# A change to a kernel

A Trainium2 kernel in raw Bass. Each change is traced through the code before it is run; then its result is given, and at the end why.

## The inputs

From the reference program:

~~~python
kernel_name = 'mk_seq_postln_d1_jaxref_r8_8a362b'
~~~

The reference program's inputs, by name, type and shape:

~~~text
L0_attn_x: float32 [16, 512, 128]
L0_attn_Wq: float32 [128, 128]
L0_attn_bq: float32 [128]
L0_attn_Wk: float32 [128, 128]
L0_attn_bk: float32 [128]
L0_attn_Wv: float32 [128, 128]
L0_attn_bv: float32 [128]
L0_attn_Wo: float32 [128, 128]
L0_attn_bo: float32 [128]
L0_attn_Wks: float32 [128]
L0_attn_bks: float32 []
L0_ffn_gate_w: float32 [8, 128]
L0_ffn_w1: float32 [8, 128, 128]
L0_ffn_w2: float32 [8, 128, 128]
L0_ffn_w3: float32 [8, 128, 128]
L0_ffn_w1s: float32 [1, 128, 128]
L0_ffn_w2s: float32 [1, 128, 128]
L0_ffn_w3s: float32 [1, 128, 128]
~~~

## The kernel

This version passes the check below. Parts that the changes do not touch are left out, as marked.

~~~python
from contextlib import ExitStack
import numpy as np
import concourse.bass as bass
from concourse import mybir
ALU = mybir.AluOpType
ACT = mybir.ActivationFunctionType
F32 = mybir.dt.float32
BF16 = mybir.dt.bfloat16
AX_X = mybir.AxisListType.X
P = 128
B, T, C = 16, 512, 128
HEADS = 16
HS = C // HEADS
KEEP = 64
QB = 64
NBLK = T // QB
NCAND = NBLK - 1
EXPERTS = 8
NE = EXPERTS + 1
HIDDEN = 128
TILES = T // P
SCALE = 1.0 / HS ** 0.5
EPS = 1e-5
MASKED = -1e30
KVS = 2 * C + 1
PAIRS = HEADS // 2
GRP = 4
SHARED = EXPERTS
ORDER = [SHARED] + list(range(EXPERTS))
CONST_PARTS = [("ident", P), ("seen", P), ("future", P), ("future0", P), ("before", P),
# ... lines 31 to 47 left out
def post_ln_layer(nc, x, x_t, wq_t, bq, w_kvs, b_kvs, wo_t, bo, gate_t, w1, w3, w2, consts, out):
    gate_dram = nc.dram_tensor("gate_dram", (2, EXPERTS, T), F32, kind="Internal").ap()
    with ExitStack() as ctx:
        def sb(name, shape, dt=F32):
            return ctx.enter_context(nc.sbuf_tensor(name, shape, dt))
        def bank(name):
            return ctx.enter_context(nc.psum_tensor(name, [P, 512], F32))
        def sem(name):
            return ctx.enter_context(nc.semaphore(name))
# ... lines 57 to 71 left out
        bias_all = sb("bias_all", [P, KVS])
        bias_new = sb("bias_new", [P, KVS])
        wo_sb = sb("wo_sb", [P, C])
        wo2 = sb("wo2", [P, 2, C])
        bo_sb = sb("bo_sb", [P, C])
        gate_w = sb("gate_w", [P, EXPERTS])
        w1_sb = sb("w1_sb", [P, NE, HIDDEN])
        w3_sb = sb("w3_sb", [P, NE, HIDDEN])
        w2_sb = sb("w2_sb", [P, NE, C])
        xt_sb = sb("xt_sb", [P, 2, T])
        xn_sb = sb("xn_sb", [P, 2, TILES, C])
        q_sb = sb("q_sb", [P, 2, T])
        qb_sb = sb("qb_sb", [P, 2, T], BF16)
        qbd = sb("qbd", [P, NBLK, HEADS, QB])
# ... lines 86 to 99 left out
        z1 = sb("z1", [P, TILES, C])
        stats = sb("stats", [P, TILES, 6])
        mv = sb("mv", [P, TILES, 2])
        rstd = sb("rstd", [P, TILES])
        eps = sb("eps", [P, TILES])
        var = sb("var", [P, TILES])
        var2 = sb("var2", [P, TILES])
        minus_half = sb("minus_half", [P, TILES])
        x1 = sb("x1", [P, 2, TILES, C])
        x1t = sb("x1t", [P, 2, T])
        lmax = sb("lmax", [P, TILES])
        lsub = sb("lsub", [P, TILES, EXPERTS])
        lexp = sb("lexp", [P, TILES, EXPERTS])
# ... lines 113 to 115 left out
        better = sb("better", [P, TILES, EXPERTS, EXPERTS])
        equal = sb("equal", [P, TILES, EXPERTS, EXPERTS])
        rank8 = sb("rank8", [P, TILES, EXPERTS])
        gate = sb("gate", [P, TILES, EXPERTS])
        gate_rows = sb("gate_rows", [EXPERTS, T])
        gate_b = sb("gate_b", [P, EXPERTS, T])
        xe = sb("xe", [P, 2, T])
        tanh_g = sb("tanh_g", [P, T])
        gated = sb("gated", [P, T])
        hid = sb("hid", [P, 2, T])
        z2 = sb("z2", [P, TILES, C])
        stats2 = sb("stats2", [P, TILES, 6])
        mv2 = sb("mv2", [P, TILES, 2])
        rstd2 = sb("rstd2", [P, TILES])
        y_sb = sb("y_sb", [P, 2, TILES, C])
        bank_a = bank("bank_a")
        bank_b = bank("bank_b")
        bank_kv = bank("bank_kv")
        bank_o = bank("bank_o")
        bank_m = bank("bank_m")
        bank_g = bank("bank_g")
        bank_u = bank("bank_u")
        bank_f = bank("bank_f")
        weights_in = sem("weights_in")
        xt_in = [sem("xt_in0"), sem("xt_in1")]
        xn_in = [sem("xn_in0"), sem("xn_in1")]
        qbd_in = [sem("qbd_in0"), sem("qbd_in1")]
        gate_out = sem("gate_out")
        gate_in = sem("gate_in")
        y_out = [sem("y_out0"), sem("y_out1")]
        tables_ready = sem("tables_ready")
        zeroed = sem("zeroed")
        half_set = sem("half_set")
        ones_zeroed = sem("ones_zeroed")
        q_done = sem("q_done")
        kv_done = sem("kv_done")
        tp_done = sem("tp_done")
        count_done = sem("count_done")
        a_done = sem("a_done")
# ... lines 155 to 157 left out
        x1t_done = sem("x1t_done")
        logit_done = sem("logit_done")
        gatet_done = sem("gatet_done")
        g_done = sem("g_done")
        u_done = sem("u_done")
# ... lines 163 to 165 left out
        kt_ready = sem("kt_ready")
        exp_done = sem("exp_done")
        x1t_ready = sem("x1t_ready")
        lexp_ready = sem("lexp_ready")
        gate_rows_ready = sem("gate_rows_ready")
        tanh_done = sem("tanh_done")
        kvs_ready = sem("kvs_ready")
        ties_done = sem("ties_done")
        beats_ready = sem("beats_ready")
        perm_ready = sem("perm_ready")
        mask_ready = sem("mask_ready")
        max_ready = sem("max_ready")
        weighted = sem("weighted")
# ... lines 179 to 181 left out
        stats_done = sem("stats_done")
        mv_ready = sem("mv_ready")
        x1_ready = sem("x1_ready")
        gate_step = sem("gate_step")
        lsub_ready = sem("lsub_ready")
        gate_ready = sem("gate_ready")
        xe_ready = sem("xe_ready")
        gated_done = sem("gated_done")
        hid_ready = sem("hid_ready")
        z2_ready = sem("z2_ready")
        stats2_done = sem("stats2_done")
        mv2_ready = sem("mv2_ready")
        waited = sem("waited")
        y_ready = sem("y_ready")
        res_ready = sem("res_ready")
        var_done = sem("var_done")
        rstd_ready = sem("rstd_ready")
        var2_done = sem("var2_done")
        rstd2_ready = sem("rstd2_ready")
        N_WEIGHTS = 12
        N_MASKED = 2 * NBLK
        PART = NBLK // 2
        QBD_DMAS = 2 * HEADS
        def wait(eng, s, count):
            if not (isinstance(count, int) and count <= 0):
                eng.wait_ge(s, count)
        class Seq:
            def __init__(self, n, half, d=0):
                self.n, self.half = n + (half + d) // 2, (half + d) % 2
                self.b = 2 * self.n + self.half
        LOOP_FROM, LOOP_TO = 2, B - 2
        def steps(eng, step):
            def peeled(b):
                step(b // 2, b % 2, lambda d: 0 <= b + d < B)
            for b in range(LOOP_FROM):
                peeled(b)
            with eng.Fori(0, (LOOP_TO - LOOP_FROM) // 2) as i:
                for half in range(2):
                    step(i + LOOP_FROM // 2, half, lambda d: True)
            for b in range(LOOP_TO, B + 2):
                peeled(b)
        block = ctx.enter_context(nc.Block())
        @block.sync
        def _(sp):
            loads = [(table[:], consts), (wq_sb[:], wq_t), (bq_sb[:], bq), (wkvs_sb[:], w_kvs),
                     (bias_all[:], b_kvs.to_broadcast([P, KVS])),
                     (bias_new[KEEP:P, :], b_kvs.to_broadcast([P - KEEP, KVS])),
                     (wo_sb[:], wo_t), (bo_sb[:], bo.to_broadcast([P, C])), (gate_w[:], gate_t),
                     (w1_sb[:], w1), (w3_sb[:], w3), (w2_sb[:], w2)]
            def load_xt(s):
                sp.dma_start(xt_sb[:, s.half, :], x_t[s.b]).then_inc(xt_in[s.half], 16)
            def load_xn(s):
                sp.dma_start(xn_sb[:, s.half, :, :],
                             x[s.b].rearrange("(t p) c -> p t c", p=P)).then_inc(xn_in[s.half], 16)
            def hold(s, count):
                wait(sp, s, count)
                sp.sem_inc(waited, 1)
            def spread_queries(s, part):
                blocks = slice(part * PART, (part + 1) * PART)
                for src, dst in ((q_sb, qbd), (qb_sb, qbd_bf)):
                    for h in range(HEADS):
                        rows = slice(h * HS, (h + 1) * HS)
                        sp.dma_start(dst[rows, blocks, h, :],
                                     src[rows, s.half, :].rearrange("p (k q) -> p k q", q=QB)[:, blocks, :]
                                     ).then_inc(qbd_in[part], 16)
            load_xt(Seq(0, 0))
            for dst, src in loads:
                sp.dma_start(dst, src).then_inc(weights_in, 16)
            load_xn(Seq(0, 0))
            sp.wait_ge(zeroed, 2)
            sp.wait_ge(q_ready, 1)
            spread_queries(Seq(0, 0), 0)
            def step(n, half, has):
                now, nxt, prev, prev2 = Seq(n, half), Seq(n, half, 1), Seq(n, half, -1), Seq(n, half, -2)
                if has(0):
                    hold(b_done, N_MASKED * now.b)
                    spread_queries(now, 1)
                if has(1):
                    hold(kv_done, NCAND * now.b)
                    load_xt(nxt)
                    hold(z1_ready, TILES * now.b)
                    load_xn(nxt)
                    hold(q_ready, nxt.b + 1)
                    hold(b_done, N_MASKED * now.b + NBLK)
                    spread_queries(nxt, 0)
                if has(-1):
                    hold(gate_rows_ready, prev.b + 1)
                    sp.dma_start(gate_dram[prev.half], gate_rows[:]).then_inc(gate_out, 16)
                    hold(gate_out, 16 * prev.b + 16)
                    hold(xe_ready, EXPERTS * prev.b)
                    sp.dma_start(gate_b[:].rearrange("p e t -> p (e t)"),
                                 gate_dram[prev.half].rearrange("e t -> (e t)").partition_broadcast(P)
                                 ).then_inc(gate_in, 16)
                if has(-2):
                    hold(y_ready, prev2.b + 1)
                    sp.dma_start(out[prev2.b].rearrange("(t p) c -> p t c", p=P),
                                 y_sb[:, prev2.half, :, :]).then_inc(y_out[prev2.half], 16)
            steps(sp, step)
            for half in range(2):
                sp.wait_ge(y_out[half], 16 * (B // 2))
        @block.gpsimd
        def _(pool):
            pool.memset(qbd[:], 0.0).then_inc(zeroed, 1)
            pool.memset(minus_half[:], -0.5).then_inc(half_set, 1)
            pool.memset(eps[:], EPS).then_inc(half_set, 1)
            pool.wait_ge(half_set, 2)
            pool.wait_ge(weights_in, 16 * N_WEIGHTS)
            def step(n, half, has):
                now, prev, prev2 = Seq(n, half), Seq(n, half, -1), Seq(n, half, -2)
                if has(0):
                    pool.wait_ge(xn_in[now.half], 16 * now.n + 16)
                    pool.tensor_tensor(xn_sb[:, now.half], xn_sb[:, now.half],
                                       bo_sb[:].unsqueeze(1).to_broadcast([P, TILES, C]),
                                       ALU.add).then_inc(res_ready, 1)
                if has(-1):
                    pool.wait_ge(mv_ready, prev.b + 1)
                    pool.tensor_tensor(var[:], mv[:, :, 1], eps[:], ALU.add).then_inc(var_done, 1)
                    pool.wait_ge(var_done, prev.b + 1)
                    pool.tensor_tensor(rstd[:], var[:], minus_half[:], ALU.pow).then_inc(rstd_ready, 1)
                if has(-2):
                    pool.wait_ge(mv2_ready, prev2.b + 1)
                    pool.tensor_tensor(var2[:], mv2[:, :, 1], eps[:], ALU.add).then_inc(var2_done, 1)
                    pool.wait_ge(var2_done, prev2.b + 1)
                    pool.tensor_tensor(rstd2[:], var2[:], minus_half[:], ALU.pow).then_inc(rstd2_ready, 1)
            steps(pool, step)
        @block.tensor
        def _(pe):
            def mm(out_, lhs, rhs, start=True, stop=True):
                return pe.matmul(out_, lhs, rhs, start=start, stop=stop, skip_group_check=True)
            m_reader = [None]
            def use_bank_m(reader, count_after):
                if m_reader[0]:
                    pe.wait_ge(*m_reader[0])
                m_reader[0] = (reader, count_after)
            def queries(s):
                pe.wait_ge(xt_in[s.half], 16 * s.n + 16)
                use_bank_m(q_ready, s.b + 1)
                mm(bank_m[:], wq_sb[:], xt_sb[:, s.half, :]).then_inc(q_done, 1)
            def project(s, c):
                wait(pe, mask_ready, NCAND * s.b + c - 1)
                if c == 1:
                    mm(bank_kv[:, 0:KVS], xt_sb[:, s.half, 0:P], wkvs_sb[:]).then_inc(kv_done, 1)
                    return
                mm(bank_kv[KEEP:P, 0:KVS], xt_sb[:, s.half, QB * c:QB * (c + 1)], wkvs_sb[:])
                pe.wait_ge(perm_ready, (NCAND - 1) * s.b + c - 1)
                mm(bank_kv[0:KEEP, 0:KVS], perm[:], kvs[:, c - 2, :]).then_inc(kv_done, 1)
            def turn(s, c):
                pe.wait_ge(kvs_ready, NCAND * s.b + c)
                pe.transpose(bank_kv[:, 3 * P:4 * P], kvs[:, c - 1, 2 * C:KVS].to_broadcast([P, P]), ident)
                use_bank_m(kt_ready, NCAND * s.b + c)
                pe.transpose(bank_m[:, 0:P], kvs[:, c - 1, 0:C], ident).then_inc(tp_done, 1)
            def count(s, c):
                pe.wait_ge(beats_ready, NCAND * s.b + c)
                mm(bank_kv[:, 3 * P:4 * P], seen_bf[:], beats[:], stop=False)
                mm(bank_kv[:, 3 * P:4 * P], ident_bf[:], future_bf[:], start=False).then_inc(count_done, 1)
            def logits_a(s, k, g):
                c = max(k, 1) - 1
# ... lines 339 to 352 left out
            def logits_b(s, k, g):
                c = max(k, 1) - 1
                wait(pe, exp_done, N_MASKED * s.b + 2 * k + g)
                mm(bank_b[:], kt[:, c, :], qbd[:, k, 8 * g:8 * g + 8, :].rearrange("p h q -> p (h q)"),
                   stop=False)
                mm(bank_b[:], mask[:, k, :], ident_bf[:].unsqueeze(1).to_broadcast([P, 4, P]),
                   start=False, stop=False)
                pe.wait_ge(max_ready, N_MASKED * s.b + 2 * k + g + 1)
                for p in range(4):
                    last = mm(bank_b[:, p * P:(p + 1) * P],
                              rowmax[:, k % 2, 4 * g + p:4 * g + p + 1].to_broadcast([P, P]),
                              negid_bf[:], start=False, stop=p == 3)
                last.then_inc(b_done, 1)
# ... lines 366 to 382 left out
            def project_out(s, j):
                pe.wait_ge(attn_ready, NBLK * s.b + 2 * j + 2)
                use_bank_m(z1_ready, TILES * s.b + j + 1)
                for h in range(2):
                    last = mm(bank_m[:, 0:C], attn[:, h].rearrange("p k q -> p (k q)"), wo2[:, h, :],
                              start=h == 0, stop=h == 1)
                last.then_inc(y_done, 1)
            def turn_x1(s):
                pe.wait_ge(x1_ready, s.b + 1)
                use_bank_m(x1t_ready, s.b + 1)
                for t in range(TILES):
                    last = pe.transpose(bank_m[:, t * P:(t + 1) * P], x1[:, s.half, t, :], ident)
                last.then_inc(x1t_done, 1)
            def gate_logits(s):
                pe.wait_ge(x1t_ready, s.b + 1)
                use_bank_m(lsub_ready, s.b + 1)
                for t in range(TILES):
                    last = mm(bank_m[:, EXPERTS * t:EXPERTS * (t + 1)], x1t[:, s.half, t * P:(t + 1) * P], gate_w[:])
                last.then_inc(logit_done, 1)
            def turn_gates(s):
                pe.wait_ge(gate_ready, s.b + 1)
                use_bank_m(gate_rows_ready, s.b + 1)
                for t in range(TILES):
                    last = pe.transpose(bank_m[0:EXPERTS, t * P:(t + 1) * P], gate[:, t, :], ident)
                last.then_inc(gatet_done, 1)
            def up(s, n):
                e = ORDER[n]
                wait(pe, hid_ready, NE * s.b + n)
                if n > 0:
                    pe.wait_ge(xe_ready, EXPERTS * s.b + n)
                src = x1t[:, s.half, :] if n == 0 else xe[:, n % 2, :]
                mm(bank_g[:], w1_sb[:, e, :], src).then_inc(g_done, 1)
                mm(bank_u[:], w3_sb[:, e, :], src).then_inc(u_done, 1)
            def down(s, n):
                e = ORDER[n]
                pe.wait_ge(hid_ready, NE * s.b + n + 1)
                if n == 0:
                    wait(pe, z2_ready, s.b)
                for t in range(TILES):
                    last = mm(bank_f[:, t * C:(t + 1) * C], hid[:, (s.half + n) % 2, t * P:(t + 1) * P], w2_sb[:, e, :],
                              start=n == 0 and t == 0, stop=n == NE - 1)
                if n == NE - 1:
                    last.then_inc(ffn_done, 1)
            pe.wait_ge(weights_in, 16 * N_WEIGHTS)
            pe.wait_ge(tables_ready, 1)
            queries(Seq(0, 0))
            project(Seq(0, 0), 1)
            turn(Seq(0, 0), 1)
            def step(n, half, has):
                now, nxt, prev, prev2 = Seq(n, half), Seq(n, half, 1), Seq(n, half, -1), Seq(n, half, -2)
                if has(0):
                    m_reader[0] = (kt_ready, NCAND * now.b + 1)
                for k in range(NBLK):
                    if has(0):
                        logits_a(now, k, 0)
                    if k < 6 and has(-2):
                        up(prev2, k + 2)
                    if k >= 6 and has(-1):
                        up(prev, k - 6)
                    if has(0):
                        logits_a(now, k, 1)
                    if k == 4 and has(-1):
                        turn_x1(prev)
                    if has(0) and k > 0:
                        logits_b(now, k - 1, 0)
                    if has(-1) and k == 0:
                        logits_b(prev, NBLK - 1, 0)
                    if has(0) and k < NCAND:
                        count(now, k + 1)
                    if k < 6 and has(-2):
                        down(prev2, k + 1)
                    if k == 6 and has(-2):
                        down(prev2, 8)
                    if k == 7 and has(-1):
                        down(prev, 0)
                    if has(0) and k > 0:
                        logits_b(now, k - 1, 1)
                    if has(-1) and k == 0:
                        logits_b(prev, NBLK - 1, 1)
                    if has(0) and k + 2 <= NCAND:
                        project(now, k + 2)
                    if has(1) and k == NBLK - 1:
                        project(nxt, 1)
                    if k in (4, 6) and has(0):
                        project_out(now, k // 2 - 2)
                    if k in (0, 2) and has(-1):
                        project_out(prev, k // 2 + 2)
                    if k >= 2 and has(0):
                        values(now, k - 2)
                    if k < 2 and has(-1):
                        values(prev, NBLK - 2 + k)
                    if has(0) and k + 2 <= NCAND:
                        turn(now, k + 2)
                    if has(1) and k == NBLK - 1:
                        turn(nxt, 1)
                    if k == 3 and has(1):
                        queries(nxt)
                    if k == 4 and has(-1):
                        gate_logits(prev)
                    if k == 5 and has(-2):
                        up(prev2, 8)
                        down(prev2, 7)
                    if k == 5 and has(-1):
                        turn_gates(prev)
            steps(pe, step)
        @block.scalar
        def _(act):
            act.wait_ge(weights_in, 16 * N_WEIGHTS)
            def queries(s):
                act.wait_ge(q_done, s.b + 1)
                act.activation(q_sb[:, s.half, :], bank_m[:], ACT.Identity, bias=bq_sb[:])
                act.activation(qb_sb[:, s.half, :], bank_m[:], ACT.Identity, bias=bq_sb[:]).then_inc(q_ready, 1)
            def pair_values(s, c):
                act.wait_ge(kvs_ready, NCAND * s.b + c)
                for pair in range(2):
                    last = act.activation(
                        vals[:, c - 1, pair].rearrange("p (g r i) -> p g r i", g=GRP, r=2)[:, :, pair, :],
                        kvs[:, c - 1, C:2 * C].rearrange("p (g r i) -> p g r i", g=GRP, r=2)[:, :, pair, :], ACT.Copy)
                last.then_inc(vals_ready, 1)
            def keys(s, c):
                act.wait_ge(tp_done, NCAND * s.b + c)
                act.activation(kt_bf[:, c - 1, :], bank_m[:, 0:P], ACT.Copy)
                act.activation(kt[:, c - 1, :], bank_m[:, 0:P], ACT.Copy).then_inc(kt_ready, 1)
            def exps(s, k, g):
                act.wait_ge(b_done, N_MASKED * s.b + 2 * k + g + 1)
                act.activation(probs[:, k % 2, 8 * g:8 * g + 8, :].rearrange("p h q -> p (h q)"),
                               bank_b[:], ACT.Exp, scale=SCALE).then_inc(exp_done, 1)
            def tanh(s, n):
                act.wait_ge(g_done, NE * s.b + n + 1)
                act.activation(tanh_g[:], bank_g[:], ACT.Tanh, scale=0.5).then_inc(tanh_done, 1)
            queries(Seq(0, 0))
            pair_values(Seq(0, 0), 1)
            keys(Seq(0, 0), 1)
            def step(n, half, has):
                now, nxt, prev, prev2 = Seq(n, half), Seq(n, half, 1), Seq(n, half, -1), Seq(n, half, -2)
                for k in range(NBLK):
                    if k < 6 and has(-2):
                        tanh(prev2, k + 2)
                    if k >= 6 and has(-1):
                        tanh(prev, k - 6)
                    if k == 4 and has(-1):
                        act.wait_ge(x1t_done, prev.b + 1)
                        act.activation(x1t[:, prev.half, :], bank_m[:], ACT.Copy).then_inc(x1t_ready, 1)
                    for g in range(2):
                        if has(0) and k > 0:
                            exps(now, k - 1, g)
                        if has(-1) and k == 0:
                            exps(prev, NBLK - 1, g)
                        if k == 5 and g == 0 and has(-1):
                            act.wait_ge(lsub_ready, prev.b + 1)
                            act.activation(lexp[:], lsub[:], ACT.Exp).then_inc(lexp_ready, 1)
                    if has(0) and k + 2 <= NCAND:
                        pair_values(now, k + 2)
                        keys(now, k + 2)
                    if has(1) and k == NBLK - 1:
                        pair_values(nxt, 1)
                        keys(nxt, 1)
                    if k == 3 and has(1):
                        queries(nxt)
                    if k == 5 and has(-2):
                        tanh(prev2, 8)
                    if k == 5 and has(-1):
                        act.wait_ge(gatet_done, prev.b + 1)
                        act.activation(gate_rows[:], bank_m[0:EXPERTS, :], ACT.Copy).then_inc(gate_rows_ready, 1)
            steps(act, step)
        @block.vector
        def _(dve):
            dve.memset(qbd_bf[:], 0.0).then_inc(zeroed, 1)
            dve.memset(vals[:], 0.0)
            dve.memset(ones_pair[:], 0.0).then_inc(ones_zeroed, 1)
            dve.memset(bias_new[0:KEEP, :], 0.0)
            dve.wait_ge(ones_zeroed, 1)
            for pair in range(2):
                dve.memset(ones_pair[:, pair, 16 * pair:16 * pair + 16], 1.0)
            dve.wait_ge(weights_in, 16 * N_WEIGHTS)
            dve.tensor_copy(ident_bf[:], ident)
            dve.tensor_scalar(negid_bf[:], ident, -1.0, None, ALU.mult)
# ... lines 560 to 565 left out
            def candidates(s, c):
                dve.wait_ge(kv_done, NCAND * s.b + c)
                bias = bias_all if c == 1 else bias_new
                dve.tensor_tensor(kvs[:, c - 1, :], bank_kv[:, 0:KVS], bias[:], ALU.add).then_inc(kvs_ready, 1)
            def ranks(s, c):
                dve.wait_ge(tp_done, NCAND * s.b + c)
                own = kvs[:, c - 1, 2 * C:KVS]
                dve.scalar_tensor_tensor(ties[:], bank_kv[:, 3 * P:4 * P], own, tables["before"],
                                         ALU.is_equal, ALU.mult).then_inc(ties_done, 1)
                dve.wait_ge(ties_done, NCAND * s.b + c)
                dve.scalar_tensor_tensor(beats[:], bank_kv[:, 3 * P:4 * P], own, ties[:],
                                         ALU.is_lt, ALU.add, accum_out=wins[:]).then_inc(beats_ready, 1)
                if c < NCAND:
                    dve.wait_ge(beats_ready, NCAND * s.b + c)
                    dve.tensor_scalar(perm[:], tables["slot"], wins[:], None, ALU.is_equal).then_inc(perm_ready, 1)
            def masks(s, c):
                dve.wait_ge(count_done, NCAND * s.b + c)
                dve.tensor_scalar(mask[:, c, :], bank_kv[:, 3 * P:4 * P], KEEP - 0.5, MASKED,
                                  ALU.is_ge, ALU.mult).then_inc(mask_ready, 1)
            def maxima(s, k, g):
                dve.wait_ge(a_done, N_MASKED * s.b + 2 * k + g + 1)
                dve.tensor_reduce(rowmax[:, k % 2, 4 * g:4 * g + 4],
                                  bank_a[:].rearrange("p (a j) -> p a j", a=4), AX_X, ALU.max).then_inc(max_ready, 1)
            def weigh(s):
                dve.wait_ge(exp_done, N_MASKED * s.b + 2)
                e = probs[0:QB, 0, :, :]
                dve.tensor_tensor(e, e, tables["times"][0:QB, :].unsqueeze(1).to_broadcast([QB, HEADS, QB]),
                                  ALU.mult).then_inc(weighted, 1)
            def normalise(s, k):
                dve.wait_ge(o_done, NBLK * s.b + k + 1)
                dve.reciprocal(rden[:].rearrange("p h q -> p (h q)"), bank_o[:, P:2 * P]).then_inc(rden_done, 1)
                dve.wait_ge(rden_done, NBLK * s.b + k + 1)
                dve.tensor_tensor(attn[:, :, k % 2, :], bank_o[:, 0:P].rearrange("p (h q) -> p h q", h=2),
                                  rden[:], ALU.mult).then_inc(attn_ready, 1)
            def residual(s, j):
                dve.wait_ge(y_done, TILES * s.b + j + 1)
                if j == 0:
                    dve.wait_ge(res_ready, s.b + 1)
                dve.tensor_tensor(z1[:, j, :], bank_m[:, 0:C], xn_sb[:, s.half, j, :], ALU.add).then_inc(z1_ready, 1)
            def layernorm_stats(s, z, z_sem, z_count, st, st_sem, mv_, mv_sem):
                dve.wait_ge(z_sem, z_count)
                for t in range(TILES):
                    dve.bn_stats(st[:, t, :], z[:, t, :]).then_inc(st_sem, 1)
                dve.wait_ge(st_sem, TILES * s.b + TILES)
                dve.sem_inc(waited, 1)
                for t in range(TILES):
                    last = dve.bn_aggr(mv_[:, t, :], st[:, t, :])
                last.then_inc(mv_sem, 1)
            def layernorm_apply(s, z, mv_, rstd_, rstd_sem, dst, dst_sem):
                dve.wait_ge(rstd_sem, s.b + 1)
                for t in range(TILES):
                    last = dve.tensor_scalar(dst[:, s.half, t, :], z[:, t, :], mv_[:, t, 0:1], rstd_[:, t:t + 1],
                                             ALU.subtract, ALU.mult)
                last.then_inc(dst_sem, 1)
            over_e = [P, TILES, EXPERTS]
            over_ee = [P, TILES, EXPERTS, EXPERTS]
            def gates_shift(s):
                logits = bank_m[:, 0:TILES * EXPERTS].rearrange("p (t e) -> p t e", e=EXPERTS)
                dve.wait_ge(logit_done, s.b + 1)
                dve.tensor_reduce(lmax[:], logits, AX_X, ALU.max).then_inc(gate_step, 1)
                dve.wait_ge(gate_step, 9 * s.b + 1)
                dve.tensor_tensor(lsub[:], logits, lmax[:].unsqueeze(2).to_broadcast(over_e),
                                  ALU.subtract).then_inc(lsub_ready, 1)
            def gates(s):
                at = [1]
                def step_of(ins):
                    at[0] += 1
                    ins.then_inc(gate_step, 1)
                    dve.wait_ge(gate_step, 9 * s.b + at[0])
                dve.wait_ge(lexp_ready, s.b + 1)
                step_of(dve.tensor_reduce(lsum[:], lexp[:], AX_X, ALU.add))
                step_of(dve.reciprocal(linv[:], lsum[:]))
                step_of(dve.tensor_tensor(score[:], lexp[:], linv[:].unsqueeze(2).to_broadcast(over_e), ALU.mult))
                other = score[:].unsqueeze(2).to_broadcast(over_ee)
                own = score[:].unsqueeze(3).to_broadcast(over_ee)
                step_of(dve.tensor_tensor(equal[:], other, own, ALU.is_equal))
                step_of(dve.tensor_tensor(equal[:].rearrange("p t e f -> p t (e f)"),
                                          equal[:].rearrange("p t e f -> p t (e f)"),
                                          tables["lower8"].unsqueeze(1).to_broadcast([P, TILES, EXPERTS ** 2]),
                                          ALU.mult))
                step_of(dve.tensor_tensor(better[:], other, own, ALU.is_gt))
                step_of(dve.tensor_tensor(better[:], better[:], equal[:], ALU.add))
                step_of(dve.tensor_reduce(rank8[:], better[:], AX_X, ALU.add))
                dve.scalar_tensor_tensor(gate[:], rank8[:], 1.5, score[:], ALU.is_lt, ALU.mult).then_inc(gate_ready, 1)
            def scale_x(s, n):
                if n == 1:
                    dve.wait_ge(gate_in, 16 * s.b + 16)
                dve.tensor_tensor(xe[:, n % 2, :], x1t[:, s.half, :], gate_b[:, ORDER[n], :],
                                  ALU.mult).then_inc(xe_ready, 1)
            def hidden(s, n):
                dve.wait_ge(tanh_done, NE * s.b + n + 1)
                dve.scalar_tensor_tensor(gated[:], tanh_g[:], 1.0, bank_g[:],
                                         ALU.add, ALU.mult).then_inc(gated_done, 1)
                dve.wait_ge(u_done, NE * s.b + n + 1)
                dve.wait_ge(gated_done, NE * s.b + n + 1)
                dve.scalar_tensor_tensor(hid[:, (s.half + n) % 2, :], gated[:], 0.5, bank_u[:],
                                         ALU.mult, ALU.mult).then_inc(hid_ready, 1)
            candidates(Seq(0, 0), 1)
            ranks(Seq(0, 0), 1)
            def step(n, half, has):
                now, nxt, prev, prev2 = Seq(n, half), Seq(n, half, 1), Seq(n, half, -1), Seq(n, half, -2)
                for k in range(NBLK):
                    if k == 5 and has(-1):
                        gates_shift(prev)
                    if has(0):
                        maxima(now, k, 0)
                    if k == 6 and has(-2):
                        hidden(prev2, 8)
                    if k == 7 and has(-1):
                        scale_x(prev, 1)
                    if k < 6 and has(-2):
                        scale_x(prev2, k + 3)
                    if has(0):
                        maxima(now, k, 1)
                    if k == 3 and has(-1):
                        layernorm_apply(prev, z1, mv, rstd, rstd_ready, x1, x1_ready)
                    if k == 7 and has(-2):
                        layernorm_apply(prev2, z2, mv2, rstd2, rstd2_ready, y_sb, y_ready)
                    if k < 6 and has(-2):
                        hidden(prev2, k + 2)
                    if has(0) and k < NCAND:
                        masks(now, k + 1)
                    if k >= 6 and has(-1):
                        hidden(prev, k - 6)
                    if k == 7 and has(-1):
                        scale_x(prev, 2)
                    if k == 1 and has(0):
                        weigh(now)
                    if k == 5 and has(-1):
                        gates(prev)
                    if has(0) and k + 2 <= NCAND:
                        candidates(now, k + 2)
                    if has(1) and k == NBLK - 1:
                        candidates(nxt, 1)
                    if k in (4, 6) and has(0):
                        residual(now, k // 2 - 2)
                    if k in (0, 2) and has(-1):
                        residual(prev, k // 2 + 2)
                    if k >= 2 and has(0):
                        normalise(now, k - 2)
                    if k < 2 and has(-1):
                        normalise(prev, NBLK - 2 + k)
                    if has(0) and k + 2 <= NCAND:
                        ranks(now, k + 2)
                    if has(1) and k == NBLK - 1:
                        ranks(nxt, 1)
                    if k == 2 and has(-1):
                        layernorm_stats(prev, z1, z1_ready, TILES * prev.b + TILES, stats, stats_done, mv, mv_ready)
                    if k == 6 and has(-2):
                        dve.wait_ge(ffn_done, prev2.b + 1)
                        dve.tensor_tensor(z2[:], bank_f[:].rearrange("p (t c) -> p t c", c=C), x1[:, prev2.half],
                                          ALU.add).then_inc(z2_ready, 1)
                        layernorm_stats(prev2, z2, z2_ready, prev2.b + 1, stats2, stats2_done, mv2, mv2_ready)
            steps(dve, step)
def kernel(**inputs):
# ... lines 721 to 741 left out
    args = [nc.dram_tensor(n, v.shape, mybir.dt.from_np(v.dtype), kind="ExternalInput").ap() for n, v in arrays.items()]
    args.append(nc.dram_tensor("out_y", (B, T, C), F32, kind="ExternalOutput").ap())
# ... lines 744 to 747 left out
~~~

## The check

Each version is built for the chip and then run in the instruction-level simulator with its race detector on. The run must end, and the outputs must be finite and agree with the reference within bounds. A version can fail by a data race, a semaphore race, a deadlock, NaN or inf, wrong values, a read of memory that it has not written, or a refusal by the build. The simulator fills memory that was never written with NaN and refuses most reads of bytes that still belong to an earlier tile.

## Change 1, to the kernel above

~~~diff
--- before.py
+++ after.py
@@ -6,6 +6,7 @@
 ACT = mybir.ActivationFunctionType
 F32 = mybir.dt.float32
 BF16 = mybir.dt.bfloat16
+F32R = mybir.dt.float32r
 AX_X = mybir.AxisListType.X
 P = 128
 B, T, C = 16, 512, 128
@@ -75,8 +76,8 @@
         wo2 = sb("wo2", [P, 2, C])
         bo_sb = sb("bo_sb", [P, C])
         gate_w = sb("gate_w", [P, EXPERTS])
-        w1_sb = sb("w1_sb", [P, NE, HIDDEN])
-        w3_sb = sb("w3_sb", [P, NE, HIDDEN])
+        w_hi = sb("w_hi", [P, 2, NE, HIDDEN], F32R)
+        w_lo = sb("w_lo", [P, 2, NE, HIDDEN], F32R)
         w2_sb = sb("w2_sb", [P, NE, C])
         xt_sb = sb("xt_sb", [P, 2, T])
         xn_sb = sb("xn_sb", [P, 2, TILES, C])
@@ -119,11 +120,15 @@
         gate = sb("gate", [P, TILES, EXPERTS])
         gate_rows = sb("gate_rows", [EXPERTS, T])
         gate_b = sb("gate_b", [P, EXPERTS, T])
-        xe = sb("xe", [P, 2, T])
+        xe = sb("xe", [P, T])
+        x_hi = sb("x_hi", [P, 2, T], F32R)
+        x_lo = sb("x_lo", [P, 2, T], F32R)
         tanh_g = sb("tanh_g", [P, T])
         gated = sb("gated", [P, T])
         hid = sb("hid", [P, 2, T])
         z2 = sb("z2", [P, TILES, C])
+        w_in = gate_b[:].rearrange("p e t -> p (e t)")[:, 0:2 * NE * HIDDEN].rearrange(
+            "p (w e h) -> p w e h", w=2, e=NE)
         stats2 = sb("stats2", [P, TILES, 6])
         mv2 = sb("mv2", [P, TILES, 2])
         rstd2 = sb("rstd2", [P, TILES])
@@ -145,6 +150,8 @@
         y_out = [sem("y_out0"), sem("y_out1")]
         tables_ready = sem("tables_ready")
         zeroed = sem("zeroed")
+        w_hi_ready = sem("w_hi_ready")
+        w_lo_ready = sem("w_lo_ready")
         half_set = sem("half_set")
         ones_zeroed = sem("ones_zeroed")
         q_done = sem("q_done")
@@ -169,6 +176,7 @@
         lexp_ready = sem("lexp_ready")
         gate_rows_ready = sem("gate_rows_ready")
         tanh_done = sem("tanh_done")
+        x_hi_ready = sem("x_hi_ready")
         kvs_ready = sem("kvs_ready")
         ties_done = sem("ties_done")
         beats_ready = sem("beats_ready")
@@ -185,7 +193,6 @@
         gate_step = sem("gate_step")
         lsub_ready = sem("lsub_ready")
         gate_ready = sem("gate_ready")
-        xe_ready = sem("xe_ready")
         gated_done = sem("gated_done")
         hid_ready = sem("hid_ready")
         z2_ready = sem("z2_ready")
@@ -198,6 +205,8 @@
         rstd_ready = sem("rstd_ready")
         var2_done = sem("var2_done")
         rstd2_ready = sem("rstd2_ready")
+        xe_ready = sem("xe_ready")
+        x_lo_ready = sem("x_lo_ready")
         N_WEIGHTS = 12
         N_MASKED = 2 * NBLK
         PART = NBLK // 2
@@ -227,7 +236,7 @@
                      (bias_all[:], b_kvs.to_broadcast([P, KVS])),
                      (bias_new[KEEP:P, :], b_kvs.to_broadcast([P - KEEP, KVS])),
                      (wo_sb[:], wo_t), (bo_sb[:], bo.to_broadcast([P, C])), (gate_w[:], gate_t),
-                     (w1_sb[:], w1), (w3_sb[:], w3), (w2_sb[:], w2)]
+                     (w_in[:, 0], w1), (w_in[:, 1], w3), (w2_sb[:], w2)]
             def load_xt(s):
                 sp.dma_start(xt_sb[:, s.half, :], x_t[s.b]).then_inc(xt_in[s.half], 16)
             def load_xn(s):
@@ -264,14 +273,6 @@
                     hold(q_ready, nxt.b + 1)
                     hold(b_done, N_MASKED * now.b + NBLK)
                     spread_queries(nxt, 0)
-                if has(-1):
-                    hold(gate_rows_ready, prev.b + 1)
-                    sp.dma_start(gate_dram[prev.half], gate_rows[:]).then_inc(gate_out, 16)
-                    hold(gate_out, 16 * prev.b + 16)
-                    hold(xe_ready, EXPERTS * prev.b)
-                    sp.dma_start(gate_b[:].rearrange("p e t -> p (e t)"),
-                                 gate_dram[prev.half].rearrange("e t -> (e t)").partition_broadcast(P)
-                                 ).then_inc(gate_in, 16)
                 if has(-2):
                     hold(y_ready, prev2.b + 1)
                     sp.dma_start(out[prev2.b].rearrange("(t p) c -> p t c", p=P),
@@ -285,24 +286,64 @@
             pool.memset(minus_half[:], -0.5).then_inc(half_set, 1)
             pool.memset(eps[:], EPS).then_inc(half_set, 1)
             pool.wait_ge(half_set, 2)
-            pool.wait_ge(weights_in, 16 * N_WEIGHTS)
+            pool.wait_ge(w_hi_ready, 1)
+            pool.tensor_tensor(w_lo[:], w_in, w_hi[:], ALU.subtract).then_inc(w_lo_ready, 1)
+            pool.wait_ge(w_lo_ready, 1)
+            def scale_x(s, n):
+                if n == 1:
+                    pool.wait_ge(gate_in, 16 * s.b + 16)
+                    wait(pool, x_lo_ready, NE * s.b)
+                else:
+                    pool.wait_ge(x_lo_ready, NE * s.b + n)
+                pool.tensor_tensor(xe[:], x1t[:, s.half, :], gate_b[:, ORDER[n], :], ALU.mult).then_inc(xe_ready, 1)
+            def split_x(s, n):
+                src = x1t[:, s.half, :] if n == 0 else xe[:]
+                half_ = (s.half + n) % 2
+                pool.wait_ge(x_hi_ready, NE * s.b + n + 1)
+                pool.tensor_tensor(x_lo[:, half_, :], src, x_hi[:, half_, :], ALU.subtract).then_inc(x_lo_ready, 1)
+            def gates_to_dram(s):
+                pool.wait_ge(gate_rows_ready, s.b + 1)
+                pool.dma_start(gate_dram[s.half], gate_rows[:]).then_inc(gate_out, 16)
+            def gates_to_all(s):
+                pool.wait_ge(gate_out, 16 * s.b + 16)
+                wait(pool, xe_ready, EXPERTS * s.b)
+                pool.dma_start(gate_b[:].rearrange("p e t -> p (e t)"),
+                               gate_dram[s.half].rearrange("e t -> (e t)").partition_broadcast(P)
+                               ).then_inc(gate_in, 16)
             def step(n, half, has):
                 now, prev, prev2 = Seq(n, half), Seq(n, half, -1), Seq(n, half, -2)
-                if has(0):
-                    pool.wait_ge(xn_in[now.half], 16 * now.n + 16)
-                    pool.tensor_tensor(xn_sb[:, now.half], xn_sb[:, now.half],
-                                       bo_sb[:].unsqueeze(1).to_broadcast([P, TILES, C]),
-                                       ALU.add).then_inc(res_ready, 1)
-                if has(-1):
-                    pool.wait_ge(mv_ready, prev.b + 1)
-                    pool.tensor_tensor(var[:], mv[:, :, 1], eps[:], ALU.add).then_inc(var_done, 1)
-                    pool.wait_ge(var_done, prev.b + 1)
-                    pool.tensor_tensor(rstd[:], var[:], minus_half[:], ALU.pow).then_inc(rstd_ready, 1)
-                if has(-2):
-                    pool.wait_ge(mv2_ready, prev2.b + 1)
-                    pool.tensor_tensor(var2[:], mv2[:, :, 1], eps[:], ALU.add).then_inc(var2_done, 1)
-                    pool.wait_ge(var2_done, prev2.b + 1)
-                    pool.tensor_tensor(rstd2[:], var2[:], minus_half[:], ALU.pow).then_inc(rstd2_ready, 1)
+                for k in range(NBLK):
+                    if k < 5 and has(-2):
+                        scale_x(prev2, k + 3)
+                        split_x(prev2, k + 3)
+                    if k == 0 and has(0):
+                        pool.wait_ge(xn_in[now.half], 16 * now.n + 16)
+                        pool.tensor_tensor(xn_sb[:, now.half], xn_sb[:, now.half],
+                                           bo_sb[:].unsqueeze(1).to_broadcast([P, TILES, C]),
+                                           ALU.add).then_inc(res_ready, 1)
+                    if k == 2 and has(-1):
+                        pool.wait_ge(mv_ready, prev.b + 1)
+                        pool.tensor_tensor(var[:], mv[:, :, 1], eps[:], ALU.add).then_inc(var_done, 1)
+                        pool.wait_ge(var_done, prev.b + 1)
+                        pool.tensor_tensor(rstd[:], var[:], minus_half[:], ALU.pow).then_inc(rstd_ready, 1)
+                    if k == 4 and has(-2):
+                        scale_x(prev2, 8)
+                        split_x(prev2, 8)
+                    if k == 5 and has(-1):
+                        gates_to_dram(prev)
+                        split_x(prev, 0)
+                        gates_to_all(prev)
+                    if k == 6 and has(-1):
+                        scale_x(prev, 1)
+                        split_x(prev, 1)
+                    if k == 6 and has(-2):
+                        pool.wait_ge(mv2_ready, prev2.b + 1)
+                        pool.tensor_tensor(var2[:], mv2[:, :, 1], eps[:], ALU.add).then_inc(var2_done, 1)
+                        pool.wait_ge(var2_done, prev2.b + 1)
+                        pool.tensor_tensor(rstd2[:], var2[:], minus_half[:], ALU.pow).then_inc(rstd2_ready, 1)
+                    if k == 7 and has(-1):
+                        scale_x(prev, 2)
+                        split_x(prev, 2)
             steps(pool, step)
         @block.tensor
         def _(pe):
@@ -408,11 +449,14 @@
             def up(s, n):
                 e = ORDER[n]
                 wait(pe, hid_ready, NE * s.b + n)
-                if n > 0:
-                    pe.wait_ge(xe_ready, EXPERTS * s.b + n)
-                src = x1t[:, s.half, :] if n == 0 else xe[:, n % 2, :]
-                mm(bank_g[:], w1_sb[:, e, :], src).then_inc(g_done, 1)
-                mm(bank_u[:], w3_sb[:, e, :], src).then_inc(u_done, 1)
+                pe.wait_ge(x_lo_ready, NE * s.b + n + 1)
+                if isinstance(s.b, int) and s.b == 0 and n == 0:
+                    pe.wait_ge(w_lo_ready, 1)
+                hi, lo = x_hi[:, (s.half + n) % 2, :], x_lo[:, (s.half + n) % 2, :]
+                for w, (bank_, done) in enumerate(((bank_g, g_done), (bank_u, u_done))):
+                    mm(bank_[:], w_hi[:, w, e, :], hi, stop=False)
+                    mm(bank_[:], w_hi[:, w, e, :], lo, start=False, stop=False)
+                    mm(bank_[:], w_lo[:, w, e, :], hi, start=False).then_inc(done, 1)
             def down(s, n):
                 e = ORDER[n]
                 pe.wait_ge(hid_ready, NE * s.b + n + 1)
@@ -442,7 +486,9 @@
                     if has(0):
                         logits_a(now, k, 1)
                     if k == 4 and has(-1):
-                        turn_x1(prev)
+                        gate_logits(prev)
+                    if k == 5 and has(-1):
+                        turn_gates(prev)
                     if has(0) and k > 0:
                         logits_b(now, k - 1, 0)
                     if has(-1) and k == 0:
@@ -467,6 +513,9 @@
                         project_out(now, k // 2 - 2)
                     if k in (0, 2) and has(-1):
                         project_out(prev, k // 2 + 2)
+                    if k == 5 and has(-2):
+                        up(prev2, 8)
+                        down(prev2, 7)
                     if k >= 2 and has(0):
                         values(now, k - 2)
                     if k < 2 and has(-1):
@@ -475,15 +524,10 @@
                         turn(now, k + 2)
                     if has(1) and k == NBLK - 1:
                         turn(nxt, 1)
-                    if k == 3 and has(1):
+                    if k == 3 and has(-1):
+                        turn_x1(prev)
+                    if k == 4 and has(1):
                         queries(nxt)
-                    if k == 4 and has(-1):
-                        gate_logits(prev)
-                    if k == 5 and has(-2):
-                        up(prev2, 8)
-                        down(prev2, 7)
-                    if k == 5 and has(-1):
-                        turn_gates(prev)
             steps(pe, step)
         @block.scalar
         def _(act):
@@ -510,6 +554,15 @@
             def tanh(s, n):
                 act.wait_ge(g_done, NE * s.b + n + 1)
                 act.activation(tanh_g[:], bank_g[:], ACT.Tanh, scale=0.5).then_inc(tanh_done, 1)
+            def upper_x(s, n):
+                wait(act, u_done, NE * s.b + n - 1)
+                if n > 0:
+                    act.wait_ge(xe_ready, EXPERTS * s.b + n)
+                else:
+                    act.wait_ge(x1t_ready, s.b + 1)
+                src = x1t[:, s.half, :] if n == 0 else xe[:]
+                act.activation(x_hi[:, (s.half + n) % 2, :], src, ACT.Copy).then_inc(x_hi_ready, 1)
+            act.activation(w_hi[:], w_in, ACT.Copy).then_inc(w_hi_ready, 1)
             queries(Seq(0, 0))
             pair_values(Seq(0, 0), 1)
             keys(Seq(0, 0), 1)
@@ -520,30 +573,38 @@
                         tanh(prev2, k + 2)
                     if k >= 6 and has(-1):
                         tanh(prev, k - 6)
+                    if k < 5 and has(-2):
+                        upper_x(prev2, k + 3)
                     if k == 4 and has(-1):
-                        act.wait_ge(x1t_done, prev.b + 1)
-                        act.activation(x1t[:, prev.half, :], bank_m[:], ACT.Copy).then_inc(x1t_ready, 1)
+                        act.wait_ge(lsub_ready, prev.b + 1)
+                        act.activation(lexp[:], lsub[:], ACT.Exp).then_inc(lexp_ready, 1)
                     for g in range(2):
                         if has(0) and k > 0:
                             exps(now, k - 1, g)
                         if has(-1) and k == 0:
                             exps(prev, NBLK - 1, g)
                         if k == 5 and g == 0 and has(-1):
-                            act.wait_ge(lsub_ready, prev.b + 1)
-                            act.activation(lexp[:], lsub[:], ACT.Exp).then_inc(lexp_ready, 1)
+                            act.wait_ge(gatet_done, prev.b + 1)
+                            act.activation(gate_rows[:], bank_m[0:EXPERTS, :], ACT.Copy).then_inc(gate_rows_ready, 1)
                     if has(0) and k + 2 <= NCAND:
                         pair_values(now, k + 2)
                         keys(now, k + 2)
                     if has(1) and k == NBLK - 1:
                         pair_values(nxt, 1)
                         keys(nxt, 1)
-                    if k == 3 and has(1):
+                    if k == 3 and has(-1):
+                        act.wait_ge(x1t_done, prev.b + 1)
+                        act.activation(x1t[:, prev.half, :], bank_m[:], ACT.Copy).then_inc(x1t_ready, 1)
+                    if k == 4 and has(1):
                         queries(nxt)
+                    if k == 4 and has(-2):
+                        upper_x(prev2, 8)
                     if k == 5 and has(-2):
                         tanh(prev2, 8)
                     if k == 5 and has(-1):
-                        act.wait_ge(gatet_done, prev.b + 1)
-                        act.activation(gate_rows[:], bank_m[0:EXPERTS, :], ACT.Copy).then_inc(gate_rows_ready, 1)
+                        upper_x(prev, 0)
+                    if k >= 6 and has(-1):
+                        upper_x(prev, k - 5)
             steps(act, step)
         @block.vector
         def _(dve):
@@ -647,11 +708,6 @@
                 step_of(dve.tensor_tensor(better[:], better[:], equal[:], ALU.add))
                 step_of(dve.tensor_reduce(rank8[:], better[:], AX_X, ALU.add))
                 dve.scalar_tensor_tensor(gate[:], rank8[:], 1.5, score[:], ALU.is_lt, ALU.mult).then_inc(gate_ready, 1)
-            def scale_x(s, n):
-                if n == 1:
-                    dve.wait_ge(gate_in, 16 * s.b + 16)
-                dve.tensor_tensor(xe[:, n % 2, :], x1t[:, s.half, :], gate_b[:, ORDER[n], :],
-                                  ALU.mult).then_inc(xe_ready, 1)
             def hidden(s, n):
                 dve.wait_ge(tanh_done, NE * s.b + n + 1)
                 dve.scalar_tensor_tensor(gated[:], tanh_g[:], 1.0, bank_g[:],
@@ -665,34 +721,24 @@
             def step(n, half, has):
                 now, nxt, prev, prev2 = Seq(n, half), Seq(n, half, 1), Seq(n, half, -1), Seq(n, half, -2)
                 for k in range(NBLK):
-                    if k == 5 and has(-1):
-                        gates_shift(prev)
                     if has(0):
                         maxima(now, k, 0)
-                    if k == 6 and has(-2):
-                        hidden(prev2, 8)
-                    if k == 7 and has(-1):
-                        scale_x(prev, 1)
-                    if k < 6 and has(-2):
-                        scale_x(prev2, k + 3)
                     if has(0):
                         maxima(now, k, 1)
-                    if k == 3 and has(-1):
-                        layernorm_apply(prev, z1, mv, rstd, rstd_ready, x1, x1_ready)
-                    if k == 7 and has(-2):
-                        layernorm_apply(prev2, z2, mv2, rstd2, rstd2_ready, y_sb, y_ready)
+                    if k == 4 and has(-1):
+                        gates_shift(prev)
                     if k < 6 and has(-2):
                         hidden(prev2, k + 2)
                     if has(0) and k < NCAND:
                         masks(now, k + 1)
                     if k >= 6 and has(-1):
                         hidden(prev, k - 6)
-                    if k == 7 and has(-1):
-                        scale_x(prev, 2)
+                    if k == 3 and has(-1):
+                        layernorm_apply(prev, z1, mv, rstd, rstd_ready, x1, x1_ready)
+                    if k == 7 and has(-2):
+                        layernorm_apply(prev2, z2, mv2, rstd2, rstd2_ready, y_sb, y_ready)
                     if k == 1 and has(0):
                         weigh(now)
-                    if k == 5 and has(-1):
-                        gates(prev)
                     if has(0) and k + 2 <= NCAND:
                         candidates(now, k + 2)
                     if has(1) and k == NBLK - 1:
@@ -701,6 +747,8 @@
                         residual(now, k // 2 - 2)
                     if k in (0, 2) and has(-1):
                         residual(prev, k // 2 + 2)
+                    if k == 5 and has(-2):
+                        hidden(prev2, 8)
                     if k >= 2 and has(0):
                         normalise(now, k - 2)
                     if k < 2 and has(-1):
@@ -709,6 +757,8 @@
                         ranks(now, k + 2)
                     if has(1) and k == NBLK - 1:
                         ranks(nxt, 1)
+                    if k == 4 and has(-1):
+                        gates(prev)
                     if k == 2 and has(-1):
                         layernorm_stats(prev, z1, z1_ready, TILES * prev.b + TILES, stats, stats_done, mv, mv_ready)
                     if k == 6 and has(-2):
~~~

### Trace

1. The hunks in order.
   - `F32R` is added.
   - `w1_sb`/`w3_sb` become `w_hi`/`w_lo`, [P,2,9,128] F32R.
   - `xe` shrinks to one slot. `x_hi`/`x_lo` [P,2,T] F32R are added. `w_in` is a view of `gate_b`.
   - New semaphores: `w_hi_ready`, `w_lo_ready`, `x_hi_ready`, `x_lo_ready`. `xe_ready` is only declared elsewhere.
   - SP: w1 and w3 load into `w_in`. The `if has(-1)` block with both gate DMAs is removed.
   - Pool: `w_lo`, `scale_x`, `split_x`, both gate DMAs, and a loop over k.
   - PE: `up` becomes three matmuls per bank. `turn_x1`, `gate_logits`, `turn_gates`, `queries`, `up(prev2, 8)` and `down(prev2, 7)` move.
   - ACT: `upper_x`, the `w_hi` copy, and moved gate work.
   - DVE: `scale_x` is removed. `gates_shift`, `gates`, `layernorm_apply` and `hidden(prev2, 8)` move.

2. Space and shapes. The weights grow by 9216 B, `xe` loses 2048 B, and `x_hi`/`x_lo` add 8192 B, so growth is 15360 B per partition. The total cannot be formed because allocations are left out, but printed sizes plus plausible hidden ones stay well below 208 KiB. `w_in` needs 2·9·128 = 2304 floats of the 4096 in `gate_b`. Each matmul outputs 512 fp32, one bank. No GpSimd operand is in PSUM. For F32R as a Pool output dtype, the Trainium skill does not say.

3. Is `w_in` still intact when read? ACT waits for `weights_in`, then writes `w_hi`. Pool waits `w_hi_ready`, writes `w_lo`, and waits `w_lo_ready` before its loop. The first overwrite of `gate_b` is Pool's own `gates_to_all` at step 1, k=5, which is later. Pool's dropped `weights_in` wait, needed for `bo_sb`, is covered through `w_hi_ready`. PE waits `w_lo_ready` at sequence 0, n=0, peeled at step 1, where `s.b` is an int. This closes.

4. Is one `xe` slot enough? `scale_x(s,n)` with n=4 waits `x_lo_ready` ≥ 9b+4, which is `split_x(s,3)` complete. That split waited `x_hi_ready` ≥ 9b+4, so ACT had read `xe` too. For n=1 the wait is 9b, the split of the previous sequence's n=8. Pool's own write-then-read of `xe` passes through `xe_ready`, ACT and `x_hi_ready`, so the eight cores' lack of mutual order does no harm.

5. `x_hi`/`x_lo` slots are (half+n)%2. `upper_x(s,2)` waits `u_done` ≥ 9b+1, so `up(s,0)` is complete. `upper_x(s+1,0)` waits 9(b+1)−1, so `up(s,7)`, the same slot, is complete. For sequence 0 the counts −1 and 0 are skipped by `wait`, and no earlier reader exists. `split_x` inherits the order through `x_hi_ready`.

6. Accumulation in `up`: the first matmul on each bank starts the group and the next two use `start=False`. Bank reuse waits `hid_ready`, after `hidden` has read both banks. High·high + high·low + low·high is the expected split; only low·low is dropped.

7. `bank_m` order in PE: k=3 `turn(now,5)`, `turn_x1`; k=4 `gate_logits`, `project_out`, `turn(now,6)`, `queries`; k=5 `turn_gates`, `turn(now,7)`. `use_bank_m` waits for the reader of each predecessor. ACT reads in matching order: keys(5), x1t, keys(6), queries, gate_rows, keys(7). At step 16 `m_reader` carries over from `project_out(15,1)`.

8. Is there a cycle?
   - Middle trip, k=4: `gate_logits` needs x1t from ACT k=3. DVE `gates_shift` follows both maxima, ACT makes `lexp`, and DVE `gates` comes at the end of k=4.
   - k=5: `turn_gates` needs `gate_ready` and `q_ready`, both from k=4. `up(prev2,8)` needs `hidden(prev2,7)`, earlier in DVE k=5, and the split of n=8 from Pool k=4. `hidden(prev2,8)` waits for tanh after `keys(now,7)`, whose `turn` needs `candidates(7)`, placed before it on DVE.
   - k=6: Pool splits n=1 before waiting `mv2_ready`, so PE's `up(prev,1)` at k=7 is fed.

   No cycle appears in the printed lines.

9. Gate buffers. `gate_rows` is rewritten by ACT only after `upper_x(s,1)`, which follows Pool's `gate_out` wait. `gates_to_all` waits `xe_ready` ≥ 8b. One gate DMA is in flight per semaphore. `x1t[half]` is rewritten two sequences on, after ACT saw `xe_ready` at 8(s−2)+8. These close.

10. The removed SP block took with it `hold(gate_rows_ready)`, `hold(gate_out)`, `hold(xe_ready)` and two SP DMAs whose completion other engines observed. What depended on those? Take `y_sb`, with two slots: DVE writes `dst[:, s.half, t, :]` after waiting only `rstd_sem`. The store reads `y_sb[:, prev2.half]` and increments `y_out`, and `y_out` is waited on only by SP after `steps(sp, step)`. So reuse of a slot was never guarded by its own semaphore; any order came from later SP DMAs in the same queue.

11. Middle trip: y(s−2) is stored at the end of SP's step s. In step s+1 SP issues `spread_queries(now,1)`, then later loads. PE's use of those queries reaches DVE, which writes y(s) at step s+2, k=7. The `qbd_in` wait is in the left-out part of `logits_a`. That chain survives. For s=14, y(12) goes out in step 14 and step 15 still spreads queries, so the chain also holds.

12. Last trip, s=15: y(13) is stored at the end of SP's step 15, from slot 1. Step 16 has neither `has(0)` nor `has(1)`. Before the change, SP then issued the gate DMAs for sequence 15, and `gate_in` ≥ 16·15+16 was waited on by DVE's `scale_x`. After it, SP's step 16 issues only y(14), on `y_out[0]`, seen by SP alone. DVE writes y(15) to slot 1 at step 17, k=7. Does any edge lead from the y(13) read to that write? Pool's new gate DMAs follow `gate_rows_ready`, not SP. `hold` increments `waited`, on which no printed line waits. The input semaphores were all raised by DMAs issued earlier. No edge is left.

13. Is the old chain valid at all? The Trainium skill says a strongly ordered semaphore write lands after that DMA engine's earlier writes, yet completion is not FIFO per issuer. The old order was therefore weak, but it was an order the detector could accept. The new tail has none. In time, the y(13) store probably finishes long before step 17, so output values should be right; only a happens-before detector would object.

14. Weighing. The handshakes of the split, the aliasing, `bank_m` and the deadlock trace all hold. The one fault is y(15) written into `y_sb` slot 1 against the y(13) store, unordered once the gate DMAs left SP's queue. The forecast is a data race; the doubt is whether the detector sees a pair so far apart in time.

Verdict before the run: it fails with a data race (chance of passing: 32 in 100).

### Result

The version failed with a data race.

~~~text
RaceCondition: Single-core race (core 0)
WRITE(y_sb) without proper synchronization with prior op READ(y_sb) that updates y_out0 to 112, but this WRITE only waited on y_out0 >= 96. The prior op is SDMA packets on HWDGE queue of SP (qSPDynamicHW) engines 0,1,2,3,4,5,6,7,8,9,10,11,12,13,14,15 (#1048 on engine 0).
Prior Instruction I-544 :  SP DMACopy out=[dt.float32@out_y_set+786432:[[128, 128], [16384, 4], [1, 128]]] in=[dt.float32@y_sb_set:[[1024, 128], [128, 4], [1, 128]]] queue=qSPDynamicHW mode=Copy oob_is_err=True cce_op=AluOpType.bypass single_packet=False ant_dge_precooked=True  update:S[y_out0]+=16
Current Instruction I-7665 : DVE TensorScalarPtr wait:S[rstd2_ready]>=15 out=[dt.float32@y_sb_set:[[1024, 128], [1, 128]]] in=[dt.float32@z2_set:[[512, 128], [1, 128]], dt.float32@mv2_set:[[8, 128], [1, 1]], dt.float32@rstd2_set:[[4, 128], [1, 1]]] op0=AluOpType.subtract reverse0=False op1=AluOpType.mult reverse1=False apply_transpose=False is_tensor_scalar_addr=False is_scalar_tensor_tensor=False is_tensor_tensor_scan=False negate_second_output=False 
~~~

## Trying a fix

The DVE write waits `rstd2_ready` >= 15, hence y(14), slot 0. DRAM offset 786432 = 12·65536 names the store of y(12), the seventh on `y_out0`, ending at 112; the write is ordered only after 96. Step 10 found the missing guard, but step 12 named y(13)/y(15), and step 11 wrongly cleared this pair. The y(12) store closes SP's step 14. Step 15 loads nothing; its `spread_queries(now, 1)` copies take eight partitions each, so at most eight engines, against sixteen read by the store. Deleting the `gate_b` DMA from SP removed the later 128-partition DMA that DVE observed. DVE must know the store two sequences back is complete. Waiting on its own `y_out` before `layernorm_apply` covers both slots, y(15) included, without depending on queue order.

~~~diff
--- before.py
+++ after.py
@@ -737,4 +737,5 @@
                         layernorm_apply(prev, z1, mv, rstd, rstd_ready, x1, x1_ready)
                     if k == 7 and has(-2):
+                        wait(dve, y_out[prev2.half], 16 * prev2.n)
                         layernorm_apply(prev2, z2, mv2, rstd2, rstd2_ready, y_sb, y_ready)
                     if k == 1 and has(0):
~~~

For y(14) the wait is 16·7 = 112, and for y(15) 112 on `y_out1`: exactly the stores before each. The next increment follows `y_ready`, hence the wait, so no semaphore race arises. SP issues the awaited store at the end of a step two earlier, needing nothing later from DVE, so no cycle forms. In the loop the count may be a runtime 0, which passes. The remaining risk is a fault in the last steps that this one hid. Chance of passing: 91 in 100.

The patched version passed the check.

The run confirms that the one wait ends the reported race and that no deadlock or semaphore race follows; the patched version was not run on a chip. The patch cures the fault for both slots of `y_sb` and keeps the whole change. It gives up only DVE's freedom to start y(s) before the store of y(s-2) has completed.

## Why change 1 failed

By the Trainium skill's DMA page, when a later descriptor completes, the earlier ones in that engine's queue have finished reading, and nothing orders different engines. A later DMA on SP's queue therefore covers a 16-engine store only if it uses all 16. In the middle trips the 128-partition loads do; the spread copies, with k = 8, reach engines 0 to 7 and leave 8 to 15 uncovered. In the kernel before the change, `scale_x` on DVE waited `gate_in` for the `gate_b` DMA.

On a chip nothing orders engines 8 to 15 either; the long gap makes a real overwrite unlikely, and no run shows it.

The trace in hindsight. The forecast was right, by the right removed DMAs but a different pair. Step 10 decided it, though its "two SP DMAs whose completion other engines observed" is false for one: `gate_out` was held by SP alone, and only `gate_in` was waited on by another engine.

Step 11's "so the chain also holds" is false, and its "That chain survives" reaches a true order in the middle trips by the wrong DMAs: the loads carry it, not the spread copies. Step 13's "The old order was therefore weak" is false: `gate_b` runs on 16 engines, and the store only reads `y_sb`. Step 14's "The one fault is y(15)" is false: there are two.

y(13) against y(15) follows from step 12, but no run reported it; the patched version waits 112 on `y_out1` for it. Step 14's doubt about distant pairs is settled: the detector reported a pair two steps apart. Step 11 leaned on the left-out `qbd_in` wait.

To carry over. When a DMA moves to another queue, list the earlier DMAs on the old queue whose buffers are reused without their own semaphore wait. Where the earlier DMA only reads the buffer, on a sync or scalar queue a remaining later DMA covers it only if the engine that reuses the buffer is ordered after that later DMA's completion, and only on the DMA engines that the later DMA uses. So count k, especially in the peeled last trips.
